# A change to a kernel

A Trainium2 kernel in raw Bass. Each change is traced through the code before it is run; then its result is given, and at the end why.

## The inputs

From the reference program:

~~~python
kernel_name = 'mk_cond_seq_d2_seqx_r4_374a93'
~~~

The reference program's inputs, by name, type and shape:

~~~text
x: float32 [16, 256, 256]
cond_1024: float32 [16, 256]
mask_BxS_bf0: bool [16, 256]
L0_cond_Wqkv: float32 [256, 768]
L0_cond_Wproj: float32 [256, 256]
L0_cond_bproj: float32 [256]
L0_cond_W1: float32 [256, 1024]
L0_cond_b1: float32 [1024]
L0_cond_W2: float32 [1024, 256]
L0_cond_b2: float32 [256]
L0_cond_g1: float32 [256]
L0_cond_be1: float32 [256]
L0_cond_g2: float32 [256]
L0_cond_be2: float32 [256]
L0_cond_Wada: float32 [256, 1536]
L0_cond_bada: float32 [1536]
L1_cond_w_adaln1: float32 [512, 256]
L1_cond_b_adaln1: float32 [512]
L1_cond_w_adaln2: float32 [512, 256]
L1_cond_b_adaln2: float32 [512]
L1_cond_wq: float32 [256, 256]
L1_cond_bq: float32 [256]
L1_cond_wk: float32 [256, 256]
L1_cond_bk: float32 [256]
L1_cond_wv: float32 [256, 256]
L1_cond_bv: float32 [256]
L1_cond_wo: float32 [256, 256]
L1_cond_bo: float32 [256]
L1_cond_w1: float32 [1024, 256]
L1_cond_b1: float32 [1024]
L1_cond_w2: float32 [256, 1024]
L1_cond_b2: float32 [256]
~~~

## The kernel

This version passes the check below. Parts that the changes do not touch are left out, as marked.

~~~python
import concourse.bass as bass
from concourse import mybir
from contextlib import ExitStack
LAYERS, B, T, D = 2, 16, 256, 256
H, HD = 16, 16
F = 4 * D
P = 128
NF, NM, NT = D // P, F // P, T // P
EPS = 1e-5
SCALE = HD ** -0.5
BIG = -1e30
GROUP = 4
NG = H // GROUP
SLOTS = H // 2
SBUFS = 4
LAG = 6
ROW_MASK, ROW_MAX, ROWS = 3 * HD, 3 * HD + 1, 3 * HD + 3
COLS, _at = {}, 0
# ... lines 19 to 21 left out
    COLS[_name] = (_at, _n)
    _at += _n
NCOLS = _at
A1, B1, G1, GB1, A2, B2, G2, GB2 = range(8)
class Step:
    def __init__(self, const, reg=None, stride=0):
        self.const, self.reg, self.stride = const, reg, stride
    def __sub__(self, k):
        return Step(self.const - k, self.reg, self.stride)
    def within(self, n):
        return self.reg is not None or 0 <= self.const < n
    def mod(self, m):
        return self.const % m
    def half(self):
        return Step(self.const // 2, self.reg, self.stride // 2)
    def count(self, each, plus=0):
        v = self.const * each + plus
        if self.reg is not None:
            return self.reg * (self.stride * each) + v
        return v if v > 0 else None
def wait(eng, sem, value):
    if value is not None:
        eng.wait_ge(sem, value)
# ... lines 45 to 49 left out
    last = n + stages - 1
    first = stages - 1
# ... lines 52 to 58 left out
        yield Step(t)
def head_place(h):
# ... lines 61 to 67 stand in the diff
    with ExitStack() as ctx:
        def sb(name, shape, dt=fp32):
            return ctx.enter_context(nc.sbuf_tensor(name, shape, dt))
        def bank(name):
            return ctx.enter_context(nc.psum_tensor(name, [P, 512], fp32))
# ... lines 73 to 96 stand in the diff
        probs = sb("probs", [P, 8, 512])
        stats = sb("stats", [P, 2, NT, 6])
# ... lines 99 to 125 stand in the diff
        half_power = sb("half_power", [P, CT])
        q_dram = nc.dram_tensor("q_dram", (2, 2, P, NF * T), fp32, kind="Internal").ap()
        k_dram = nc.dram_tensor("k_dram", (2, 2, P, NF * T), fp32, kind="Internal").ap()
        mask_dram = nc.dram_tensor("mask_dram", (B, T), fp32, kind="Internal").ap()
        s_bank = [bank(f"s_bank{i}") for i in range(2)]
        st_bank = [bank(f"st_bank{i}") for i in range(2)]
        o_bank = [bank(f"o_bank{i}") for i in range(2)]
        g_bank = [bank(f"g_bank{i}") for i in range(2)]
# ... lines 134 to 139 stand in the diff
        vones_set = sem("vones_set")
        chain = sem("chain")
        expneg = sem("expneg")
        silu_ready = sem("silu_ready")
        mods_ready = sem("mods_ready")
        setup_done = sem("setup_done")
        maskf_ready = sem("maskf_ready")
        mask_stored = sem("mask_stored")
# ... lines 148 to 151 left out
        m_shifted = sem("m_shifted")
        mv_ready = sem("mv_ready")
# ... lines 154 to 159 stand in the diff
        v_ready = sem("v_ready")
        q_hi = sem("q_hi")
        k_hi = sem("k_hi")
        q_lo = sem("q_lo")
        k_lo = sem("k_lo")
        v_copied = sem("v_copied")
        q_stored = sem("q_stored")
# ... lines 167 to 176 left out
        negmaxT_copied = sem("negmaxT_copied")
        st_ready = sem("st_ready")
        exp_done = sem("exp_done")
        pv_done = sem("pv_done")
        o_copied = sem("o_copied")
        oT_ready = sem("oT_ready")
# ... lines 183 to 189 stand in the diff
        x_added = sem("x_added")
        m_stats = sem("m_stats")
        m_mv = sem("m_mv")
# ... lines 193 to 201 stand in the diff
        m_added = sem("m_added")
# ... lines 203 to 209 stand in the diff
        def xrows(b, tiles, first=0):
            at = b.count(NT * D, first * D)
            return x_sb[:, bass.ds(0 if at is None else at, tiles * D)]
        def in_layer(layer, b):
# ... lines 214 to 222 stand in the diff
            for i in range(4):
# ... lines 224 to 246 stand in the diff
                c, a = t - 3, t - 1
                if c.within(B):
# ... lines 249 to 254 left out
                if a.within(B):
# ... lines 256 to 273 left out
                    for half in (0, 1):
# ... lines 275 to 277 left out
                        sp.dma_start(dst[0:HD], src[0]).then_inc(stack_loaded[par], 16)
                        sp.dma_start(dst[HD:3 * HD], src).then_inc(stack_loaded[par], 16)
# ... lines 280 to 285 left out
                                .then_inc(mask_loaded[par], 16)
            for layer in range(LAYERS):
# ... lines 288 to 296 stand in the diff
                             x_sb[:, bass.ds(i * (CT * D), CT * D)].rearrange("p (t d) -> p t d", d=D))\
                    .then_inc(out_stored, 16)
            sp.wait_ge(out_stored, 16 * NCH)
        @block.tensor
        def _(pe):
            mm, transpose = nc.tensor.matmul, nc.tensor.transpose
            pe.wait_ge(vec_loaded, 16 * VEC_LOADS)
# ... lines 304 to 328 stand in the diff
                which = USES[at][1]
                for back in range(1, 6 * len(USES)):
                    ago, pos = divmod(at - back, len(USES))
                    user, its, behind, emptied, each = USES[pos]
                    when = t - (behind - ago)
                    if its == which and when.within(B):
                        g = in_layer(layer, when)
                        pe.wait_ge(emptied, g.count(each, 1 if user == "oT0" else each))
                        return g_bank[which]
                return g_bank[which]
# ... lines 339 to 387 left out
            def step(layer, t):
                a, b, c, d = t - 1, t - 2, t - 3, t - 4
                ga, gb, gc, gd = (in_layer(layer, s) for s in (a, b, c, d))
                for s in range(H):
# ... lines 392 to 405 left out
                    if s == 1 and c.within(B):
                        pe.wait_ge(negmax_ready, gc.count(1, 1))
                        bank = take(layer, t, "negmaxT")
                        for i in range(NT):
                            src = negmax[:, gc.mod(2), i].bitcast(fp32).rearrange("p a b s -> p (a b s)")
                            last = transpose(bank[0:32, i * P:(i + 1) * P], src, ident[:])
                        last.then_inc(negmaxT_ready, 1)
# ... lines 413 to 433 stand in the diff
                            pe.wait_ge(o_copied, gd.count(NG, NG))
                        bank = take(layer, t, f"oT{i}")
# ... lines 436 to 438 left out
                        last.then_inc(oT_ready, 1)
                    if s == 10 and c.within(B):
                        attend(layer, gc, 0)
                    if s == 11 and d.within(B):
                        pe.wait_ge(attn_ready, gd.count(2, 2))
                        bank = take(layer, t, "attnT")
                        for f in range(NF):
                            for i in range(NT):
                                last = transpose(bank[:, f * T + i * P:f * T + (i + 1) * P],
# ... lines 448 to 459 stand in the diff
                    if s == 15 and d.within(B):
                        pe.wait_ge(y_copied, gd.count(1, 1))
                        bank = take(layer, t, "yT")
                        for i in range(NT):
                            for f in range(NF):
# ... lines 465 to 476 stand in the diff
                ga, gb, gc = (s - (-NCH * layer) for s in (a, b, c))
# ... lines 478 to 484 stand in the diff
                        last.then_inc(m_xT, 1)
                for m in range(NM):
                    if m == NM // 2 and c.within(NCH):
                        pe.wait_ge(m_ycopied, gc.count(2, 2))
                        for i in range(2):
                            wait(pe, m_added, gc.count(2))
# ... lines 491 to 495 left out
                            last.then_inc(m_yT, 1)
                    if b.within(NCH):
# ... lines 498 to 521 stand in the diff
        @block.scalar
# ... lines 523 to 531 stand in the diff
                ga, gc, gd = (in_layer(layer, s) for s in (a, c, d))
                def exponentials(g, h):
                    act.wait_ge(st_ready, g.count(H, h + 1))
                    wait(act, pv_done, g.count(NG, h // GROUP - 1))
# ... lines 536 to 538 left out
                def outputs(g, r):
                    act.wait_ge(pv_done, g.count(NG, r + 1))
                    if r == 0:
                        wait(act, oT_ready, g.count(2, -2))
                    activation(o_sb[:, g.mod(2), r, :], o_bank[r % 2][:, 0:T], ACT.Copy).then_inc(o_copied, 1)
                def high(ready, done, stored, bank, split, first):
                    act.wait_ge(ready, ga.count(1, 1))
                    wait(act, stored, ga.count(16))
                    if layer == 0:
                        activation(split[:, 0], bank[:].rearrange("p (f n) -> p f n", f=NF), ACT.Copy)\
                            .then_inc(done, 1)
                    else:
                        for f in range(NF):
                            last = activation(split[:, 0, f], bank[:, f * T:(f + 1) * T], ACT.Identity,
                                              bias=cols[:, cq + first + f:cq + first + f + 1])
                        last.then_inc(done, 1)
                for s in range(H):
                    if s < LAG and d.within(B):
                        exponentials(gd, s + H - LAG)
                    if s >= LAG and c.within(B):
                        exponentials(gc, s - LAG)
# ... lines 560 to 597 stand in the diff
                        for f in range(NF):
                            last = activation(y_sb[:, f], g_bank[0][:, f * T:(f + 1) * T], ACT.Identity,
                                              scale=tab(layer, G1, f, d), bias=tab(layer, GB1, f, d))
                        last.then_inc(y_copied, 1)
                    if s == 14 and c.within(B):
                        outputs(gc, 1)
            def mlp_step(layer, t):
                a, b = t, t - 1
                ga, gb = (s - (-NCH * layer) for s in (a, b))
                def modulate(dst, src, f, scale, shift, chunk):
                    for k in range(2):
                        batch = Step(chunk.const * 2 + k, chunk.reg, chunk.stride * 2)
                        last = activation(dst[:, k * T:(k + 1) * T], src[:, k * T:(k + 1) * T], ACT.Identity,
                                          scale=tab(layer, scale, f, batch), bias=tab(layer, shift, f, batch))
                    return last
                if a.within(NCH):
# ... lines 614 to 627 stand in the diff
                        if f == 0:
# ... lines 629 to 637 stand in the diff
                for t in steps(act, NCH, 3, 2):
                    mlp_step(layer, t)
        @block.vector
        def _(dve):
            v = nc.vector
            links = [0]
            def link(ins):
# ... lines 645 to 660 stand in the diff
                assert have == n
# ... lines 662 to 670 stand in the diff
            for first, ka, kb, kg, kgb, g, be, bias in ((0, A1, B1, G1, GB1, "g1", "be1", "bproj"),
                                                        (3, A2, B2, G2, GB2, "g2", "be2", "b2_0")):
# ... lines 673 to 712 left out
            def step(layer, t):
                n, a, b, d = t, t - 1, t - 2, t - 4
                gn, ga, gb, gd = (in_layer(layer, s) for s in (n, a, b, d))
                for s in range(H):
                    if b.within(B):
                        if s == 0:
                            wait(dve, negmax_ready, gb.count(1, -1))
                        dve.wait_ge(s_ready, gb.count(H, s + 1))
# ... lines 721 to 724 left out
                        else:
# ... lines 726 to 734 stand in the diff
                            dve.wait_ge(x_loaded[n.const // 4], 16)
                        elif layer == 0 and n.const == 4:
# ... lines 737 to 740 left out
                    if s == 12 and n.within(B):
                        wait(dve, xT_ready, gn.count(1, -1))
# ... lines 743 to 776 left out
                if d.within(B):
                    dve.wait_ge(yT_ready, gd.count(1, 1))
# ... lines 779 to 786 stand in the diff
                    statistics(rows, CT, stats_m[:, ga.mod(2)], mv_m[:, ga.mod(2)], m_stats, m_mv, ga,
                               (m_xn, ga.count(1, -1)))
# ... lines 789 to 794 stand in the diff
                        dve.wait_ge(m_yT, gc.count(2, i + 1))
                        rows = xrows(b, 2, 2 * i)
                        v.tensor_tensor(rows, g_bank[i][:], rows, ALU.add).then_inc(m_added, 1)
# ... lines 798 to 807 stand in the diff
        def _(pool):
            g_ = nc.gpsimd
            g_.memset(half_power[:], -0.5).then_inc(power_set, 1)
            pool.wait_ge(power_set, 1)
            def inverse_deviation(dst, var, tiles, shifted, g, done):
                g_.tensor_scalar(dst, var, EPS, 1.0, ALU.add, ALU.mult).then_inc(shifted, 1)
# ... lines 814 to 820 stand in the diff
            def mlp_step(layer, t):
                if t.within(NCH):
                    g = t - (-NCH * layer)
                    wait_apart(pool, m_mv, g.count(1, 1), pool_passed)
# ... lines 825 to 831 stand in the diff
                for t in steps(pool, NCH, 3, 2):
                    mlp_step(layer, t)
def kernel(**inputs):
# ... lines 835 to 838 left out
    def rows(w):
        return np.ascontiguousarray(w.reshape(-1, P, w.shape[1]).transpose(1, 0, 2))
    def columns(v):
        return v.reshape(-1, P).T
    order = np.array([((4 * t + i) * 2 + par) * HD + d
                      for t in range(NF) for par in range(2) for d in range(HD) for i in range(4)])
    wqkv0 = a["L0_cond_Wqkv"]
    q0, k0, v0 = wqkv0[:, 0:D], wqkv0[:, D:2 * D], wqkv0[:, 2 * D:]
    q1, k1, v1 = a["L1_cond_wq"].T, a["L1_cond_wk"].T, a["L1_cond_wv"].T
# ... lines 848 to 853 left out
    mask_words[:, :, 0] = a["mask_BxS_bf0"].view(np.uint8)
    arrays = {
# ... lines 856 to 864 stand in the diff
        "ada1_in": rows(np.concatenate([a["L1_cond_w_adaln1"].T, a["L1_cond_w_adaln2"].T], axis=1)),
# ... lines 866 to 879 left out
~~~

## The check

Each version is built for the chip and then run in the instruction-level simulator with its race detector on. The run must end, and the outputs must be finite and agree with the reference within bounds. A version can fail by a data race, a semaphore race, a deadlock, NaN or inf, wrong values, a read of memory that it has not written, or a refusal by the build. The simulator fills memory that was never written with NaN and refuses most reads of bytes that still belong to an earlier tile. The race detector takes semaphore waits and drains, with what follows from them, as order. Queue order serves between TensorE's matmuls and transposes, except in the row-tile case below; on another engine it does not order a compute instruction's write after an earlier compute instruction's read, whatever the distance. It also counts as data races, when nothing orders them, two engines on one PSUM bank and 32-partition quadrant, reads included; two matmuls from different row tiles of one tiling mode into one bank and quadrant; and two Pool instructions in which different Q7 cores both read or both write the same 16 partitions, the cores being counted from each operand's start partition. A wait on an engine's compute instruction covers its earlier compute instructions. Most reads of SBUF or PSUM bytes last written under another tensor's name are refused, padding included.

## Change 1, to the kernel above

~~~diff
--- before.py
+++ after.py
@@ -61,7 +61,7 @@
     pair, parity = h // 2, h % 2
     tile, i = pair // 4, pair % 4
     return 64 * parity, i * NF + tile
-def build(nc, x_in, cond_in, mask_in, wqkv_in, wproj_in, w1_in, w2_in, ada0_in, ada1_in, cols_in, ident_in,
+def build(nc, x_in, cond_in, mask_in, wa_in, w1_in, w2_in, ada0_in, ada1_in, cols_in, ident_in,
           tri_in, out):
     fp32, f32r, bf16 = mybir.dt.float32, mybir.dt.float32r, mybir.dt.bfloat16
     ALU, ACT, AX = mybir.AluOpType, mybir.ActivationFunctionType, mybir.AxisListType
@@ -73,24 +73,14 @@
         def sem(name):
             return ctx.enter_context(nc.semaphore(name))
         x_sb = sb("x_sb", [P, B * NT * D])
-        wqkv = sb("wqkv", [P, LAYERS, NF, 3 * D])
-        wproj = sb("wproj", [P, LAYERS, NF, D])
-        w1 = sb("w1", [P, NF, F])
-        w2 = sb("w2", [P, NM, D])
+        wa = sb("wa", [P, 2, NF, 4 * D], f32r)
+        wm_raw = sb("wm_raw", [P, NF * F + NM * D])
         cols = sb("cols", [P, NCOLS])
         ident = sb("ident", [P, P])
         ident16 = sb("ident16", [P, P], bf16)
-        tri = sb("tri", [P, P])
         tri16 = sb("tri16", [P, P], bf16)
-        cond = sb("cond", [P, NF, B])
-        silu = sb("silu", [P, NF, B])
-        sig = sb("sig", [P, NF, B])
-        mod0 = sb("mod0", [P, 6 * NF, B])
-        mod1 = sb("mod1", [P, 4 * NF, B])
         bfold = sb("bfold", [P, NF])
         table = [sb(f"table{l}", [P, 8 * NF * B]) for l in range(LAYERS)]
-        mask_int = sb("mask_int", [B, T], mybir.dt.int32)
-        maskf = sb("maskf", [B, T], f32r)
         q_stack = sb("q_stack", [P, SBUFS, SLOTS, T], f32r)
         k_stack = sb("k_stack", [P, SBUFS, SLOTS, T], f32r)
         v_sb = sb("v_sb", [P, SBUFS, NT, H, 32])
@@ -99,27 +89,47 @@
         mv = sb("mv", [P, 2, NT, 2])
         rstd = sb("rstd", [P, 2, NT])
         xn = sb("xn", [P, 2, NT, D])
-        xmT = sb("xmT", [P, 2, NF, T])
-        q_split = sb("q_split", [P, 2, NF, T], f32r)
-        k_split = sb("k_split", [P, 2, NF, T], f32r)
+        xm_full = sb("xm_full", [P, NF, T])
+        xmT = sb("xmT", [P, 2, 2, NF, T], f32r)
+        qk_split = sb("qk_split", [P, 2, 2, NF, T], f32r)
+        q_split, k_split = qk_split[:, 0], qk_split[:, 1]
         maxima = sb("maxima", [P, 2, H, 3])
         negmax = sb("negmax", [P, 2, NT, 2, 2, SLOTS], f32r)
         negmaxT = sb("negmaxT", [32, 2, T], f32r)
         o_sb = sb("o_sb", [P, 2, NG, T])
         rsum = sb("rsum", [P, 2, H])
         attn = sb("attn", [P, 2, NT, D])
-        attnT = sb("attnT", [P, NF, T])
+        attnT = sb("attnT", [P, 2, NF, T], f32r)
         y_sb = sb("y_sb", [P, NF, T])
-        ada0 = probs[:].rearrange("p a n -> p (a n)")[:, 0:NF * 6 * D].rearrange("p (f n) -> p f n", f=NF)
-        ada1 = o_sb[:].rearrange("p a g n -> p (a g n)").rearrange("p (f n) -> p f n", f=NF)
-        hT = probs
         CH = 2 * T
         CT = CH // P
-        xn_m = o_sb[:].rearrange("p a g n -> p (a g n)").rearrange("p (a t n) -> p a t n", a=2, t=CT)
-        xmT_m = v_sb[:].rearrange("p a t h n -> p (a t h n)")[:, 0:2 * NF * CH]\
-            .rearrange("p (a f n) -> p a f n", a=2, f=NF)
-        y_m = v_sb[:].rearrange("p a t h n -> p (a t h n)")[:, 2 * NF * CH:4 * NF * CH]\
-            .rearrange("p (a f n) -> p a f n", a=2, f=NF)
+        v_flat = v_sb[:].rearrange("p a t h n -> p (a t h n)")
+        o_flat = o_sb[:].rearrange("p a g n -> p (a g n)")
+        maskf = attnT[0:B, 0, 0]
+        attn_flat = attn[:].rearrange("p a t n -> p (a t n)")
+        at = 0
+        def in_attn(kinds):
+            nonlocal at
+            at += kinds * B
+            return attn_flat[:, at - kinds * B:at].rearrange("p (j b) -> p j b", b=B)
+        cond, silu, sig, mod0, mod1 = (in_attn(n) for n in (NF, NF, NF, 6 * NF, 4 * NF))
+        tri = attn_flat[:, at:at + P]
+        mask_int = attn_flat[0:B, at + P:at + P + T].bitcast(mybir.dt.int32)
+        ada0 = wm_raw[:, 0:NF * 6 * D].rearrange("p (f n) -> p f n", f=NF)
+        ada1 = probs[:].rearrange("p a n -> p (a n)")[:, 0:NF * 4 * D].rearrange("p (f n) -> p f n", f=NF)
+        wa_raw = [w[:, 0:NF * 4 * D].rearrange("p (f n) -> p f n", f=NF) for w in (o_flat, v_flat)]
+        wo_raw = y_sb[:]
+        w1_raw = wm_raw[:, 0:NF * F].rearrange("p (f n) -> p f n", f=NF)
+        w2_raw = wm_raw[:, NF * F:].rearrange("p (m n) -> p m n", m=NM)
+        q_flat = q_stack[:].rearrange("p a s n -> p (a s n)")
+        w1 = q_flat[:, 0:2 * NF * F].rearrange("p (a f n) -> p a f n", a=2, f=NF)
+        w2 = q_flat[:, 2 * NF * F:].rearrange("p (a m n) -> p a m n", a=2, m=NM)
+        hT = k_stack[:].rearrange("p a s n -> p (a s n)").rearrange("p (a m n) -> p a m n", a=2, m=NM)
+        h_full = probs[:, 0:2]
+        xm_full_m = probs[:, 2:4]
+        y_m = probs[:, 4:8].rearrange("p (a f) n -> p a f n", a=2)
+        xn_m = o_flat.rearrange("p (a t n) -> p a t n", a=2, t=CT)
+        xmT_m = qk_split[:].rearrange("p c a f n -> p (c a f n)").rearrange("p (a f n) -> p a f n", a=2, f=NF)
         stats_m = sb("stats_m", [P, 2, CT, 6])
         mv_m = sb("mv_m", [P, 2, CT, 2])
         rstd_m = sb("rstd_m", [P, 2, CT])
@@ -134,6 +144,10 @@
         vec_loaded = sem("vec_loaded")
         x_loaded = [sem(f"x_loaded{i}") for i in range(4)]
         wa_loaded = sem("wa_loaded")
+        wo_loaded = sem("wo_loaded")
+        wa_split = sem("wa_split")
+        wa_high, w_high = sem("wa_high"), sem("w_high")
+        w_split = sem("w_split")
         wm_loaded = sem("wm_loaded")
         ones_set = sem("ones_set")
         rows_set = sem("rows_set")
@@ -154,6 +168,7 @@
         rstd_ready = sem("rstd_ready")
         xn_ready = sem("xn_ready")
         xT_ready = sem("xT_ready")
+        xm_high = sem("xm_high")
         xmT_ready = sem("xmT_ready")
         q_ready = sem("q_ready")
         k_ready = sem("k_ready")
@@ -183,7 +198,8 @@
         rsum_ready = sem("rsum_ready")
         attn_ready = sem("attn_ready")
         attnT_ready = sem("attnT_ready")
-        attnT_copied = sem("attnT_copied")
+        attnT_hi = sem("attnT_hi")
+        attnT_lo = sem("attnT_lo")
         proj_ready = sem("proj_ready")
         y_copied = sem("y_copied")
         yT_ready = sem("yT_ready")
@@ -193,9 +209,12 @@
         m_rstd = sem("m_rstd")
         m_xn = sem("m_xn")
         m_xT = sem("m_xT")
+        m_xhigh = sem("m_xhigh")
         m_xmT = sem("m_xmT")
         m_h = sem("m_h")
         m_gelu = sem("m_gelu")
+        m_hhigh = sem("m_hhigh")
+        m_hT = sem("m_hT")
         m_y = sem("m_y")
         m_ycopied = sem("m_ycopied")
         m_yT = sem("m_yT")
@@ -203,7 +222,7 @@
         out_stored = sem("out_stored")
         block = ctx.enter_context(nc.Block())
         NCH = B * T // CH
-        VEC_LOADS, STACK_LOADS = 8, 8
+        VEC_LOADS, STACK_LOADS = 7, 8
         def tab(layer, kind, f, b):
             at = b.count(1, (kind * NF + f) * B)
             return table[layer][:, bass.ds(0 if at is None else at, 1)]
@@ -214,9 +233,8 @@
             return b - (-B * layer)
         @block.sync
         def _(sp):
-            for dst, src in [(ident[:], ident_in), (cols[:], cols_in), (cond[:], cond_in), (mask_int[:], mask_in),
-                             (tri[:], tri_in), (ada0[:, 0], ada0_in[:, 0]), (ada0[:, 1], ada0_in[:, 1]),
-                             (ada1, ada1_in)]:
+            for dst, src in [(ident[:], ident_in), (cols[:], cols_in), (cond, cond_in), (mask_int, mask_in),
+                             (tri, tri_in), (ada0, ada0_in), (ada1, ada1_in)]:
                 sp.dma_start(dst, src).then_inc(vec_loaded, 16)
             n = B * NT // 4
             xt = x_in.rearrange("(t p) d -> p t d", p=P)
@@ -224,23 +242,23 @@
                 sp.dma_start(x_sb[:, i * n * D:(i + 1) * n * D].rearrange("p (t d) -> p t d", d=D),
                              xt[:, i * n:(i + 1) * n, :]).then_inc(x_loaded[i], 16)
                 if i == 0:
-                    for l in range(LAYERS):
-                        sp.dma_start(wqkv[:, l], wqkv_in[l]).then_inc(wa_loaded, 16)
-                        sp.dma_start(wproj[:, l], wproj_in[l]).then_inc(wa_loaded, 16)
-            sp.wait_ge(ones_set, 2)
-            ones = q_split[:].rearrange("p a f n -> p (a f n)").bitcast(fp32)
-            zeros = k_split[:].rearrange("p a f n -> p (a f n)").bitcast(fp32)
-            for p in (0, 64):
-                qs = q_stack[:].rearrange("p a s n -> p (a s n)").bitcast(fp32)
-                ks = k_stack[:].rearrange("p a s n -> p (a s n)").bitcast(fp32)
-                sp.dma_start(qs[p + ROW_MASK:p + ROW_MASK + 1, :], ones[0:8, :]).then_inc(rows_set, 16)
-                sp.dma_start(ks[p + ROW_MAX:p + ROW_MAX + 2, :], ones[0:16, :]).then_inc(rows_set, 16)
-                sp.dma_start(ks[p + ROW_MASK:p + ROW_MASK + 1, :], zeros[0:8, :]).then_inc(rows_set, 16)
+                    sp.dma_start(wa_raw[0], wa_in[0]).then_inc(wa_loaded, 16)
+                    sp.dma_start(wo_raw, wa_in[1][:, :, 3 * D:]).then_inc(wo_loaded, 16)
+            def constant_rows(layer):
+                sp.wait_ge(ones_set, 2 * (layer + 1))
+                ones, zeros = (x.rearrange("p a f n -> p (a f n)").bitcast(fp32) for x in (q_split, k_split))
+                for p in (0, 64):
+                    qs, ks = (x[:].rearrange("p a s n -> p (a s n)").bitcast(fp32) for x in (q_stack, k_stack))
+                    sp.dma_start(qs[p + ROW_MASK:p + ROW_MASK + 1, :], ones[0:8, :]).then_inc(rows_set, 16)
+                    sp.dma_start(ks[p + ROW_MAX:p + ROW_MAX + 2, :], ones[0:16, :]).then_inc(rows_set, 16)
+                    sp.dma_start(ks[p + ROW_MASK:p + ROW_MASK + 1, :], zeros[0:8, :]).then_inc(rows_set, 16)
+            constant_rows(0)
             sp.wait_ge(maskf_ready, 1)
-            sp.dma_start(mask_dram, maskf[:].bitcast(fp32)).then_inc(mask_stored, 16)
-            sp.dma_start(w1[:], w1_in[0]).then_inc(wm_loaded, 16)
-            sp.dma_start(w2[:], w2_in[0]).then_inc(wm_loaded, 16)
+            sp.dma_start(mask_dram, maskf.bitcast(fp32)).then_inc(mask_stored, 16)
             sp.wait_ge(mask_stored, 16)
+            sp.wait_ge(mods_ready, 1)
+            sp.dma_start(w1_raw, w1_in[0]).then_inc(wm_loaded, 16)
+            sp.dma_start(w2_raw, w2_in[0]).then_inc(wm_loaded, 16)
             def when(sem, value):
                 wait_apart(sp, sem, value, sp_passed)
             def step(layer, t):
@@ -288,9 +306,12 @@
                 for t in steps(sp, B, 5, 4):
                     step(layer, t)
                 if layer == 0:
-                    sp.wait_ge(m_y, 2 * NCH)
-                    sp.dma_start(w1[:], w1_in[1]).then_inc(wm_loaded, 16)
-                    sp.dma_start(w2[:], w2_in[1]).then_inc(wm_loaded, 16)
+                    sp.wait_ge(pv_done, NG * B)
+                    sp.dma_start(wa_raw[1], wa_in[1]).then_inc(wa_loaded, 16)
+                    sp.wait_ge(w_split, 2 * NM)
+                    sp.dma_start(w1_raw, w1_in[1]).then_inc(wm_loaded, 16)
+                    sp.dma_start(w2_raw, w2_in[1]).then_inc(wm_loaded, 16)
+                    constant_rows(1)
             with sp.Fori(0, NCH) as i:
                 when(m_added, i * 2 + (2 * NCH + 2))
                 sp.dma_start(out.rearrange("(c t p) d -> p c t d", p=P, t=CT)[:, bass.ds(i, 1)].squeeze(1),
@@ -304,25 +325,29 @@
             pe.wait_ge(silu_ready, 1)
             for j in range(6 * NF):
                 for f in range(NF):
-                    mm(g_bank[0][:, j * B:(j + 1) * B], ada0[:, f, j * P:(j + 1) * P], silu[:, f, :],
+                    mm(g_bank[0][:, j * B:(j + 1) * B], ada0[:, f, j * P:(j + 1) * P], silu[:, f],
                        start=(f == 0), stop=(f == NF - 1))
             for j in range(4 * NF):
                 for f in range(NF):
-                    mm(g_bank[1][:, j * B:(j + 1) * B], ada1[:, f, j * P:(j + 1) * P], cond[:, f, :],
+                    mm(g_bank[1][:, j * B:(j + 1) * B], ada1[:, f, j * P:(j + 1) * P], cond[:, f],
                        start=(f == 0), stop=(f == NF - 1))
-            pe.wait_ge(wa_loaded, 16 * 2 * LAYERS)
+            pe.wait_ge(wo_loaded, 16)
             c0 = COLS["bv"][0]
             for m in range(NF):
                 for f in range(NF):
-                    last = mm(o_bank[0][:, m:m + 1], wproj[:, 1, f, m * P:(m + 1) * P], cols[:, c0 + f:c0 + f + 1],
+                    last = mm(o_bank[0][:, m:m + 1], wo_raw[:, f, m * P:(m + 1) * P], cols[:, c0 + f:c0 + f + 1],
                               start=(f == 0), stop=(f == NF - 1))
             last.then_inc(mods_ready, 1)
             pe.wait_ge(setup_done, 1)
-            pe.wait_ge(rows_set, 96)
-            pe.wait_ge(vones_set, 1)
-            USES = [("xT", 0, 1, xmT_ready, 1), ("negmaxT", 1, 3, negmaxT_copied, 1), ("q", 0, 1, q_lo, 1),
+            TERMS = [(0, 0), (1, 0), (0, 1)]
+            def product(dst, weights, rows, f, tiles):
+                for n, (i, j) in enumerate(TERMS):
+                    last = mm(dst, weights[i], rows[j], start=(f == 0 and n == 0),
+                              stop=(f == tiles - 1 and n == len(TERMS) - 1))
+                return last
+            USES = [("xT", 0, 1, xm_high, 1), ("negmaxT", 1, 3, negmaxT_copied, 1), ("q", 0, 1, q_lo, 1),
                     ("k", 1, 1, k_lo, 1), ("v", 0, 1, v_copied, 1), ("oT0", 1, 4, attn_ready, 2),
-                    ("oT1", 0, 4, attn_ready, 2), ("attnT", 1, 4, attnT_copied, 1), ("proj", 0, 4, y_copied, 1),
+                    ("oT1", 0, 4, attn_ready, 2), ("attnT", 1, 4, attnT_lo, 1), ("proj", 0, 4, y_copied, 1),
                     ("yT", 1, 4, x_added, 1)]
             def take(layer, t, name):
                 at = [u[0] for u in USES].index(name)
@@ -413,21 +438,23 @@
                     if s == 2:
                         if d.within(B):
                             attend(layer, gd, 2)
-                        if a.within(B):
-                            pe.wait_ge(xmT_ready, ga.count(1, 1))
-                            project(layer, take(layer, t, "q"), ga, 0).then_inc(q_ready, 1)
-                    if s == 4 and a.within(B):
-                        project(layer, take(layer, t, "k"), ga, D).then_inc(k_ready, 1)
+                    if s == 3 and a.within(B):
+                        pe.wait_ge(xmT_ready, ga.count(1, 1))
+                        pe.wait_ge(wa_split, layer + 1)
+                        project(take(layer, t, "q"), ga, 0).then_inc(q_ready, 1)
+                    if s == 5 and a.within(B):
+                        project(take(layer, t, "k"), ga, D).then_inc(k_ready, 1)
                     if s == 6:
                         if d.within(B):
                             attend(layer, gd, 3)
-                        if a.within(B):
-                            bank = take(layer, t, "v")
-                            for i in range(NT):
-                                for f in range(NF):
-                                    last = mm(bank[:, i * D:(i + 1) * D], xmT[:, ga.mod(2), f, i * P:(i + 1) * P],
-                                              wqkv[:, layer, f, 2 * D:3 * D], start=(f == 0), stop=(f == NF - 1))
-                            last.then_inc(v_ready, 1)
+                    if s == 7 and a.within(B):
+                        bank = take(layer, t, "v")
+                        for i in range(NT):
+                            for f in range(NF):
+                                last = product(bank[:, i * D:(i + 1) * D],
+                                               [xmT[:, ga.mod(2), e, f, i * P:(i + 1) * P] for e in range(2)],
+                                               [wa[:, e, f, 2 * D:3 * D] for e in range(2)], f, NF)
+                        last.then_inc(v_ready, 1)
                     if s in (8, 9) and d.within(B):
                         i = s - 8
                         if i == 0:
@@ -448,12 +475,13 @@
                                                  attn[:, gd.mod(2), i, f * P:(f + 1) * P], ident[:])
                         last.then_inc(attnT_ready, 1)
                     if s == 13 and d.within(B):
-                        pe.wait_ge(attnT_copied, gd.count(1, 1))
+                        pe.wait_ge(attnT_lo, gd.count(1, 1))
                         bank = take(layer, t, "proj")
                         for m in range(NF):
+                            at = 3 * D + m * P
                             for f in range(NF):
-                                last = mm(bank[:, m * T:(m + 1) * T], wproj[:, layer, f, m * P:(m + 1) * P],
-                                          attnT[:, f, :], start=(f == 0), stop=(f == NF - 1))
+                                last = product(bank[:, m * T:(m + 1) * T], [wa[:, e, f, at:at + P] for e in range(2)],
+                                               [attnT[:, e, f, :] for e in range(2)], f, NF)
                         last.then_inc(proj_ready, 1)
                     if s == 14 and c.within(B):
                         attend(layer, gc, 1)
@@ -465,12 +493,12 @@
                                 last = transpose(bank[:, i * D + f * P:i * D + (f + 1) * P],
                                                  y_sb[:, f, i * P:(i + 1) * P], ident[:])
                         last.then_inc(yT_ready, 1)
-            def project(layer, bank, g, first):
+            def project(bank, g, first):
                 for m in range(NF):
+                    at = first + m * P
                     for f in range(NF):
-                        last = mm(bank[:, m * T:(m + 1) * T],
-                                  wqkv[:, layer, f, first + m * P:first + (m + 1) * P],
-                                  xmT[:, g.mod(2), f, :], start=(f == 0), stop=(f == NF - 1))
+                        last = product(bank[:, m * T:(m + 1) * T], [wa[:, e, f, at:at + P] for e in range(2)],
+                                       [xmT[:, g.mod(2), e, f, :] for e in range(2)], f, NF)
                 return last
             def mlp_step(layer, t):
                 a, b, c = t, t - 1, t - 2
@@ -478,7 +506,7 @@
                 if a.within(NCH):
                     pe.wait_ge(m_xn, ga.count(1, 1))
                     for f in range(NF):
-                        wait(pe, m_xmT, ga.count(2, f - 1))
+                        wait(pe, m_xhigh, ga.count(2, f - 1))
                         for i in range(CT):
                             last = transpose(s_bank[f][:, i * P:(i + 1) * P],
                                              xn_m[:, ga.mod(2), i, f * P:(f + 1) * P], ident[:])
@@ -498,24 +526,29 @@
                         if m == 0:
                             pe.wait_ge(m_xmT, gb.count(2, 2))
                         wait(pe, m_gelu, gb.count(NM, m - 1))
+                        if b.reg is None and b.const == 0:
+                            pe.wait_ge(w_split, 2 * NM * layer + m + 1)
                         for f in range(NF):
-                            last = mm(st_bank[m % 2][:, :], w1[:, f, m * P:(m + 1) * P], xmT_m[:, gb.mod(2), f, :],
-                                      start=(f == 0), stop=(f == NF - 1))
+                            last = product(st_bank[m % 2][:, :], [w1[:, e, f, m * P:(m + 1) * P] for e in range(2)],
+                                           [xmT_m[:, e, f, :] for e in range(2)], f, NF)
                         last.then_inc(m_h, 1)
                 if b.within(NCH):
                     for o in range(NF):
                         wait(pe, m_ycopied, gb.count(2, o - 1))
                         for m in range(NM):
                             if o == 0:
-                                pe.wait_ge(m_gelu, gb.count(NM, m + 1))
-                            last = mm(o_bank[o][:, :], w2[:, m, o * P:(o + 1) * P], hT[:, m, :],
-                                      start=(m == 0), stop=(m == NM - 1))
+                                pe.wait_ge(m_hT, gb.count(NM, m + 1))
+                                if b.reg is None and b.const == 0:
+                                    pe.wait_ge(w_split, 2 * NM * layer + NM + m + 1)
+                            last = product(o_bank[o][:, :], [w2[:, e, m, o * P:(o + 1) * P] for e in range(2)],
+                                           [hT[:, e, m, :] for e in range(2)], m, NM)
                         last.then_inc(m_y, 1)
             for layer in range(LAYERS):
+                pe.wait_ge(rows_set, 96 * (layer + 1))
+                pe.wait_ge(vones_set, layer + 1)
                 for t in steps(pe, B, 5, 4):
                     step(layer, t)
                 pe.wait_ge(x_added, B * (layer + 1))
-                pe.wait_ge(wm_loaded, 32 * (layer + 1))
                 for t in steps(pe, NCH, 3, 2):
                     mlp_step(layer, t)
                 pe.wait_ge(m_added, 2 * NCH * (layer + 1))
@@ -523,9 +556,9 @@
         def _(act):
             activation = nc.scalar.activation
             act.wait_ge(vec_loaded, 16 * VEC_LOADS)
-            activation(sig[:], cond[:], ACT.Exp, scale=-1.0).then_inc(expneg, 1)
+            activation(sig, cond, ACT.Exp, scale=-1.0).then_inc(expneg, 1)
             act.wait_ge(setup_done, 1)
-            act.wait_ge(rows_set, 96)
+            act.wait_ge(mask_stored, 16)
             cq = COLS["bqk"][0]
             def step(layer, t):
                 a, c, d = t - 1, t - 3, t - 4
@@ -560,38 +593,38 @@
                     if s == 0 and a.within(B):
                         act.wait_ge(xT_ready, ga.count(1, 1))
                         wait(act, v_ready, ga.count(1, -1))
-                        for f in range(NF):
-                            last = activation(xmT[:, ga.mod(2), f], g_bank[0][:, f * T:(f + 1) * T], ACT.Identity,
-                                              scale=tab(layer, A1, f, a), bias=tab(layer, B1, f, a))
-                        last.then_inc(xmT_ready, 1)
+                        wait(act, xmT_ready, ga.count(1))
+                        for dst in (xm_full, xmT[:, ga.mod(2), 0]):
+                            for f in range(NF):
+                                last = activation(dst[:, f], g_bank[0][:, f * T:(f + 1) * T], ACT.Identity,
+                                                  scale=tab(layer, A1, f, a), bias=tab(layer, B1, f, a))
+                        last.then_inc(xm_high, 1)
                     if s == 1 and c.within(B):
                         act.wait_ge(negmaxT_ready, gc.count(1, 1))
                         wait(act, max_loaded[gc.mod(2)], gc.half().count(32))
                         activation(negmaxT[:, gc.mod(2), :], g_bank[1][0:32, 0:T], ACT.Copy)\
                             .then_inc(negmaxT_copied, 1)
-                    if s == 2:
-                        if d.within(B):
-                            outputs(gd, 2)
-                        if a.within(B):
-                            high(q_ready, q_hi, q_stored, g_bank[0], q_split, 0)
-                    if s == 4 and a.within(B):
+                    if s == 2 and d.within(B):
+                        outputs(gd, 2)
+                    if s == 3 and a.within(B):
+                        high(q_ready, q_hi, q_stored, g_bank[0], q_split, 0)
+                    if s == 5 and a.within(B):
                         high(k_ready, k_hi, k_stored, g_bank[1], k_split, NF)
-                    if s == 6:
-                        if d.within(B):
-                            outputs(gd, 3)
-                        if a.within(B):
-                            act.wait_ge(v_ready, ga.count(1, 1))
-                            wait(act, pv_done, ga.count(NG, NG - SBUFS * NG))
-                            activation(v_sb[:, ga.mod(SBUFS), :, :, 0:HD],
-                                       g_bank[0][:].rearrange("p (i h d) -> p i h d", i=NT, h=H), ACT.Copy)\
-                                .then_inc(v_copied, 1)
+                    if s == 6 and d.within(B):
+                        outputs(gd, 3)
+                    if s == 7 and a.within(B):
+                        act.wait_ge(v_ready, ga.count(1, 1))
+                        wait(act, pv_done, ga.count(NG, NG - SBUFS * NG))
+                        activation(v_sb[:, ga.mod(SBUFS), :, :, 0:HD],
+                                   g_bank[0][:].rearrange("p (i h d) -> p i h d", i=NT, h=H), ACT.Copy)\
+                            .then_inc(v_copied, 1)
                     if s == 10 and c.within(B):
                         outputs(gc, 0)
                     if s == 11 and d.within(B):
                         act.wait_ge(attnT_ready, gd.count(1, 1))
                         wait(act, proj_ready, gd.count(1))
-                        activation(attnT[:], g_bank[1][:].rearrange("p (f n) -> p f n", f=NF), ACT.Copy)\
-                            .then_inc(attnT_copied, 1)
+                        activation(attnT[:, 0], g_bank[1][:].rearrange("p (f n) -> p f n", f=NF), ACT.Copy)\
+                            .then_inc(attnT_hi, 1)
                     if s == 13 and d.within(B):
                         act.wait_ge(proj_ready, gd.count(1, 1))
                         wait(act, yT_ready, gd.count(1))
@@ -614,14 +647,16 @@
                     for f in range(NF):
                         act.wait_ge(m_xT, ga.count(2, f + 1))
                         if f == 0:
-                            wait(act, m_h, ga.count(NM, -NM))
-                        modulate(xmT_m[:, ga.mod(2), f], s_bank[f], f, A2, B2, a).then_inc(m_xmT, 1)
+                            wait(act, m_h, ga.count(NM))
+                        wait(act, m_xmT, ga.count(2, f - 1))
+                        modulate(xm_full_m[:, f], s_bank[f], f, A2, B2, a)
+                        modulate(xmT_m[:, 0, f], s_bank[f], f, A2, B2, a).then_inc(m_xhigh, 1)
                 if b.within(NCH):
                     cb = COLS[f"b1_{layer}"][0]
-                    wait(act, m_y, gb.count(2))
                     for m in range(NM):
                         act.wait_ge(m_h, gb.count(NM, m + 1))
-                        activation(hT[:, m, :], st_bank[m % 2][:, :], ACT.Gelu, bias=cols[:, cb + m:cb + m + 1])\
+                        wait(act, m_hT, gb.count(NM, m - 1))
+                        activation(h_full[:, m % 2], st_bank[m % 2][:, :], ACT.Gelu, bias=cols[:, cb + m:cb + m + 1])\
                             .then_inc(m_gelu, 1)
                     for f in range(NF):
                         act.wait_ge(m_y, gb.count(2, f + 1))
@@ -629,9 +664,11 @@
                             wait(act, m_yT, gb.count(2, -2))
                         modulate(y_m[:, gb.mod(2), f], o_bank[f], f, G2, GB2, b).then_inc(m_ycopied, 1)
             for layer in range(LAYERS):
+                act.wait_ge(rows_set, 96 * (layer + 1))
                 if layer:
                     act.wait_ge(m_yT, 2 * NCH * layer)
                     act.wait_ge(vones_set, layer + 1)
+                    act.wait_ge(m_hT, NM * NCH * layer)
                 for t in steps(act, B, 5, 4):
                     step(layer, t)
                 act.wait_ge(x_added, B * (layer + 1))
@@ -645,16 +682,34 @@
                 links[0] += 1
                 ins.then_inc(chain, 1)
                 dve.wait_ge(chain, links[0])
-            v.memset(q_split[:].bitcast(fp32), 1.0).then_inc(ones_set, 1)
-            v.memset(k_split[:].bitcast(fp32), 0.0).then_inc(ones_set, 1)
+            def ones_and_zeros():
+                v.memset(q_split.bitcast(fp32), 1.0).then_inc(ones_set, 1)
+                v.memset(k_split.bitcast(fp32), 0.0).then_inc(ones_set, 1)
+            def split(dst, src, high, last_high, low):
+                v.tensor_copy(dst[0], src).then_inc(high, 1)
+                dve.wait_ge(high, last_high)
+                v.tensor_tensor(dst[1], src, dst[0], ALU.subtract).then_inc(low, 1)
+            def split_attention_weights(layer):
+                dve.wait_ge(wa_loaded, 16 * (layer + 1))
+                split([wa[:, e] for e in range(2)], wa_raw[layer], wa_high, layer + 1, wa_split)
+            def split_mlp_weights(layer):
+                n = 2 * NM * layer
+                dve.wait_ge(wm_loaded, 32 * (layer + 1))
+                for m in range(NM):
+                    at = slice(m * P, (m + 1) * P)
+                    split([w1[:, e, :, at] for e in range(2)], w1_raw[:, :, at], w_high, n + m + 1, w_split)
+                for m in range(NM):
+                    split([w2[:, e, m] for e in range(2)], w2_raw[:, m], w_high, n + NM + m + 1, w_split)
+            ones_and_zeros()
+            split_attention_weights(0)
             dve.wait_ge(vec_loaded, 16 * VEC_LOADS)
             v.tensor_copy(ident16[:], ident[:])
-            v.tensor_copy(tri16[:], tri[:])
-            v.tensor_scalar(maskf[:], mask_int[:], BIG, None, ALU.mult).then_inc(maskf_ready, 1)
+            v.tensor_copy(tri16[:], tri)
+            v.tensor_scalar(maskf, mask_int, BIG, None, ALU.mult).then_inc(maskf_ready, 1)
             dve.wait_ge(expneg, 1)
-            link(v.tensor_scalar(sig[:], sig[:], 1.0, None, ALU.add))
-            link(v.reciprocal(sig[:], sig[:]))
-            v.tensor_tensor(silu[:], sig[:], cond[:], ALU.mult).then_inc(silu_ready, 1)
+            link(v.tensor_scalar(sig, sig, 1.0, None, ALU.add))
+            link(v.reciprocal(sig, sig))
+            v.tensor_tensor(silu, sig, cond, ALU.mult).then_inc(silu_ready, 1)
             dve.wait_ge(mods_ready, 1)
             def col(name, n):
                 first, have = COLS[name]
@@ -662,9 +717,9 @@
                 return cols[:, first:first + n].unsqueeze(2).to_broadcast((P, n, B))
             def kind(layer, k):
                 return table[layer][:, k * NF * B:(k + 1) * NF * B].rearrange("p (f b) -> p f b", f=NF)
-            link(v.tensor_tensor(mod0[:], g_bank[0][:, 0:6 * NF * B].rearrange("p (j b) -> p j b", b=B),
+            link(v.tensor_tensor(mod0, g_bank[0][:, 0:6 * NF * B].rearrange("p (j b) -> p j b", b=B),
                                  col("bada", 6 * NF), ALU.add))
-            link(v.tensor_tensor(mod1[:], g_bank[1][:, 0:4 * NF * B].rearrange("p (j b) -> p j b", b=B),
+            link(v.tensor_tensor(mod1, g_bank[1][:, 0:4 * NF * B].rearrange("p (j b) -> p j b", b=B),
                                  col("bada1", 4 * NF), ALU.add))
             c0 = COLS["bo"][0]
             link(v.tensor_tensor(bfold[:], o_bank[0][:, 0:NF], cols[:, c0:c0 + NF], ALU.add))
@@ -726,9 +781,13 @@
                             v.reduce_max(maxima[:, gb.mod(2), s, 0:2],
                                          s_bank[s % 2][:].rearrange("p (i n) -> p i n", n=T), AX.X)\
                                 .then_inc(max_done, 1)
-                    if s == 2 and a.within(B):
+                    if s == 3 and a.within(B):
                         low(layer, ga, q_hi, q_lo, g_bank[0], q_split, 0)
-                    if s == 4 and a.within(B):
+                    if s == 11 and d.within(B):
+                        dve.wait_ge(attnT_hi, gd.count(1, 1))
+                        v.tensor_tensor(attnT[:, 1], g_bank[1][:].rearrange("p (f n) -> p f n", f=NF), attnT[:, 0],
+                                        ALU.subtract).then_inc(attnT_lo, 1)
+                    if s == 5 and a.within(B):
                         low(layer, ga, k_hi, k_lo, g_bank[1], k_split, NF)
                     if s == 10 and n.within(B):
                         if n.reg is None:
@@ -779,8 +838,8 @@
                     rows = xrows(d, NT)
                     v.tensor_tensor(rows, g_bank[1][:], rows, ALU.add).then_inc(x_added, 1)
             def mlp_step(layer, t):
-                a, c = t, t - 2
-                ga, gc = (s - (-NCH * layer) for s in (a, c))
+                a, h, c = t, t - 1, t - 2
+                ga, gh, gc = (s - (-NCH * layer) for s in (a, h, c))
                 if a.within(NCH):
                     b = Step(a.const * 2, a.reg, a.stride * 2)
                     rows = xrows(b, CT)
@@ -789,6 +848,22 @@
                     wait(dve, m_xT, ga.count(2, -2))
                     normalise(rows, CT, xn_m[:, ga.mod(2)], mv_m[:, ga.mod(2)], rstd_m[:, ga.mod(2)], m_rstd, m_xn,
                               ga)
+                    for f in range(NF):
+                        dve.wait_ge(m_xhigh, ga.count(2, f + 1))
+                        v.tensor_tensor(xmT_m[:, 1, f], xm_full_m[:, f], xmT_m[:, 0, f], ALU.subtract)\
+                            .then_inc(m_xmT, 1)
+                if t.const == 0 and t.reg is None:
+                    split_mlp_weights(layer)
+                    if layer == 0:
+                        split_attention_weights(1)
+                if h.within(NCH):
+                    for m in range(NM):
+                        dve.wait_ge(m_gelu, gh.count(NM, m + 1))
+                        if m == 0:
+                            wait(dve, m_y, gh.count(2))
+                        v.tensor_copy(hT[:, 0, m], h_full[:, m % 2]).then_inc(m_hhigh, 1)
+                        dve.wait_ge(m_hhigh, gh.count(NM, m + 1))
+                        v.tensor_tensor(hT[:, 1, m], h_full[:, m % 2], hT[:, 0, m], ALU.subtract).then_inc(m_hT, 1)
                 if c.within(NCH):
                     b = Step(c.const * 2, c.reg, c.stride * 2)
                     for i in range(2):
@@ -798,10 +873,11 @@
             for layer in range(LAYERS):
                 if layer:
                     dve.wait_ge(m_added, 2 * NCH * layer)
+                    ones_and_zeros()
                 for t in steps(dve, B, 5, 4):
                     step(layer, t)
                 dve.wait_ge(x_added, B * (layer + 1))
-                dve.wait_ge(oT_ready, 2 * B * (layer + 1))
+                dve.wait_ge(st_ready, B * H * (layer + 1))
                 for t in steps(dve, NCH, 3, 2):
                     mlp_step(layer, t)
         @block.gpsimd
@@ -814,7 +890,12 @@
                 pool.wait_ge(shifted, g.count(1, 1))
                 g_.tensor_tensor(dst, dst, half_power[:, 0:tiles], ALU.pow).then_inc(done, 1)
             def step(layer, t):
-                n, gn = t, in_layer(layer, t)
+                n, a = t, t - 1
+                gn, ga = in_layer(layer, n), in_layer(layer, a)
+                if a.within(B):
+                    pool.wait_ge(xm_high, ga.count(1, 1))
+                    g_.tensor_tensor(xmT[:, ga.mod(2), 1], xm_full[:], xmT[:, ga.mod(2), 0], ALU.subtract)\
+                        .then_inc(xmT_ready, 1)
                 if n.within(B):
                     wait_apart(pool, mv_ready, gn.count(1, 1), pool_passed)
                     inverse_deviation(rstd[:, gn.mod(2)], mv[:, gn.mod(2), :, 1], NT, var_shifted, gn, rstd_ready)
@@ -825,7 +906,7 @@
                     inverse_deviation(rstd_m[:, g.mod(2)], mv_m[:, g.mod(2), :, 1], CT, m_shifted, g, m_rstd)
             for layer in range(LAYERS):
                 if layer:
-                    pool.wait_ge(m_yT, 2 * NCH * layer)
+                    pool.wait_ge(wa_split, 2)
                 g_.memset(v_sb[:, :, :, :, HD:32], 1.0).then_inc(vones_set, 1)
                 for t in steps(pool, B, 5, 4):
                     step(layer, t)
@@ -856,9 +937,8 @@
         "x_in": a["x"].reshape(B * T, D),
         "cond_in": rows(a["cond_1024"].T),
         "mask_in": mask_words.view(np.int32)[:, :, 0],
-        "wqkv_in": np.stack([rows(np.concatenate([q0[:, order], k0[:, order], v0], axis=1)),
-                             rows(np.concatenate([q1[:, order], k1[:, order], v1], axis=1))]),
-        "wproj_in": np.stack([rows(a["L0_cond_Wproj"]), rows(a["L1_cond_wo"].T)]),
+        "wa_in": np.stack([rows(np.concatenate([q0[:, order], k0[:, order], v0, a["L0_cond_Wproj"]], axis=1)),
+                           rows(np.concatenate([q1[:, order], k1[:, order], v1, a["L1_cond_wo"].T], axis=1))]),
         "w1_in": np.stack([rows(a["L0_cond_W1"]), rows(a["L1_cond_w1"].T)]),
         "w2_in": np.stack([rows(a["L0_cond_W2"]), rows(a["L1_cond_w2"].T)]),
         "ada0_in": rows(a["L0_cond_Wada"]),
~~~

### Trace

1. Hunks in order.
 - Signature: `wa_in` replaces `wqkv_in` and `wproj_in`.
 - Buffers: `wa`, `wm_raw`, `xm_full`, doubled `xmT` and `attnT`, `qk_split`. Views into `attn`, `probs`, `o_sb`, `v_sb`, `y_sb`, `q_stack` and `k_stack` carry setup data and MLP data.
 - Semaphores: `wo_loaded`, `wa_split`, `wa_high`, `w_high`, `w_split`, `xm_high`, `attnT_hi/lo`, `m_xhigh`, `m_hhigh`, `m_hT`. `VEC_LOADS` is 7.
 - Sync: new loads, `constant_rows` per layer, layer 1 reloads.
 - Tensor: three-term `product`; q, k, v moved to s = 3, 5, 7; new waits.
 - Scalar: `xm_full` plus high part; attention copies at 3, 5, 7; MLP waits changed; gelu goes to `h_full`.
 - Vector: splits, `attnT` low at s = 11, MLP low parts, layer waits.
 - Pool: low part of `xmT`; layer 1 waits `wa_split`.
 - Host arrays: `wa_in` stacked.

2. Space, in bytes per partition. `x_sb` 32768, `wa` 16384, `wm_raw` 16384, the identity and tri tiles 1024, tables and `bfold` 2056, the stacks 65536, `v_sb` 16384, `probs` 16384, statistics 144, `xn` 4096, `xm_full` 2048, `xmT` 8192, `qk_split` 8192, `maxima` 384, `negmax` 512, `negmaxT` 2048, `o_sb` 8192, `rsum` 128, `attn` 4096, `attnT` 4096, `y_sb` 2048, MLP statistics and `half_power` 304. The sum is 211400, plus `cols`, whose length is partly hidden (about 60 columns, 240 bytes). 208 KiB is 212992. It appears to fit, by a little over 1 KiB.

3. View sizes, in words. `ada0` 3072 of 4096 in `wm_raw`; `ada1` 2048 of 4096; `wa_raw` 2048 in `o_sb` (2048) and `v_sb` (4096). `in_attn` uses 26*16 = 416, tri ends at 544, mask at 800, of 1024. `w1` and `w2` need 4096 each, which is `q_stack`'s 8192. `hT` is 2*8*512 = 8192. All are inside, and each alias is a view of the same tensor, so names agree.

4. Is setup data overwritten early? `w1_raw` lands on `ada0` after `sp.wait_ge(mods_ready, 1)`, which the tensor engine raises after its ada matmuls. `wa_raw[0]` in `o_sb` is read by the vector engine before `setup_done`, and scalar waits on that before writing `o_sb`. `maskf` lies in `attnT`; `act.wait_ge(mask_stored, 16)` closes it.

5. Attention, first trip, batch 0. Scalar writes `xm_full`, then the high part, and raises `xm_high`. Pool waits for it, subtracts, raises `xmT_ready`. The next batch's `wait(act, xmT_ready, ga.count(1))` protects `xm_full`, and `v_ready` protects the older `xmT` slot. Pool takes the low part of t-1 before the deviation of t, and nothing in t-1 needs batch t's deviation, so no cycle arises there.

6. g_bank[1] at s = 11: scalar reads it, raises `attnT_hi`, vector waits, reads, raises `attnT_lo`; the `attnT` entry of `USES` now names `attnT_lo`. The two readers are ordered, so no bank conflict. Whether the vector engine computes `attn` before this wait lies in left-out lines (743 to 776); no verdict rests on that.

7. Does the MLP overwrite live data on entry? Vector waits `st_ready` = 256 for layer 0, so the tensor engine's reads of both stacks are over. `xn_m` lies on `o_sb`: the last `yT_ready` follows the oT transposes in matmul program order, and the Trainium skill's TensorE page says matmuls complete in that order. Closed. Layer 1 weights: `wa_raw[1]` loads after `pv_done` = 64 into `v_sb`, and Pool waits `wa_split` 2 before its memset.

8. MLP slots. Formerly `xmT_m` had two chunk slots and scalar waited `ga.count(NM, -NM)`. Now the axis of two is high and low, so there is one chunk slot, and the line is `wait(act, m_h, ga.count(NM))`. Can that value be reached at the point where scalar waits?
 - t = 0, ga = 0: count gives 0, so None, no wait. Scalar modulates chunk 0; `b` is -1, no gelu.
 - t = 1, ga = 1: scalar enters the `a` block first, passes `m_xT` >= 3, then at f = 0 waits `m_h` >= 8.

9. Who raises `m_h` to 8? The tensor engine at t = 1, with b = 0 and gb = 0. It waits `m_xmT` >= 2, which chunk 0 supplied, and `w_split`. Then `wait(pe, m_gelu, gb.count(NM, m - 1))`: m = 0 gives -1, none; m = 1 gives 0, none; m = 2 gives 1. So `m_h` reaches 2 and the tensor engine stops for `m_gelu` >= 1.

10. Who raises `m_gelu` to 1? Only scalar's `activation(h_full[:, m % 2], ...)` in `if b.within(NCH)`, with b = t - 1 = 0 at t = 1. In the program it stands after the `a` block of the same t, where scalar waits for `m_h` >= 8. Could it have been issued at t = 0? There b = -1 and `within` is false. Scalar's instruction stream is in order, so the wait blocks everything behind it.

11. Is there another source? `m_h` is raised once per m, only by the tensor engine; `m_gelu` only by scalar. Two st_bank buffers allow just two m_h before a gelu. Vector's `m_hT` chain waits on `m_gelu` too, so it adds no progress. The cycle is scalar waits m_h 8, tensor waits m_gelu 1. The old value, 8*(1-1) = 0, gave no wait at t = 1.

12. Later trips would repeat it: t = 3 would need `m_h` 24 while the gelus of chunk 2 stand behind the wait. Neither engine reaches them.

13. Remaining MLP waits, briefly. `wait(act, m_xmT, ga.count(2, f - 1))` protects `xm_full_m[:, f]`. `wait(act, m_hT, gb.count(NM, m - 1))` protects the two `h_full` slots. `wait(dve, m_y, gh.count(2))` protects the single `hT` and asks for the previous chunk only, whose work vector has already done. These close. Layer 1's `act.wait_ge(m_hT, NM * NCH * layer)` covers vector's reads of `probs`.

14. Weighing. No unordered access was found before the MLP; space is tight but appears to fit; one attention order is hidden. The MLP cycle holds on every schedule, at the second trip of layer 0, between scalar and tensor. The forecast is a hang.

Verdict before the run: it deadlocks (chance of passing: 3 in 100).

### Result

The version deadlocked.

~~~text
DeadlockException: Deadlock detected!
simulate(): machine quiescent with 17 timeline(s) still parked — deadlock:
  core 0 I-10581: parked on SemWait { wait: SyncWait { sync_type: semaphore, id: 177, ant_name: Some("m_xhigh"), wait_mode: sem_ge_imm, wait_value: Some(3), wait_reg: None }, receive_overhead_ns: 7 }
  core 0 I-12306: parked on SemWait { wait: SyncWait { sync_type: semaphore, id: 173, ant_name: Some("m_mv"), wait_mode: sem_ge_reg, wait_value: None, wait_reg: Some("Pool_tmp_12303") }, receive_overhead_ns: 8 }
  core 0 I-327: parked on SemWait { wait: SyncWait { sync_type: semaphore, id: 112, ant_name: Some("ones_set"), wait_mode: sem_ge_imm, wait_value: Some(4), wait_reg: None }, receive_overhead_ns: 0 }
[cut]
~~~

## Trying a fix

Steps 8 to 10 found it. The printed part, which is cut, shows vector parked on `m_xhigh` 3, chunk 1's first high part, behind scalar's wait for `m_h` 8; Pool's `m_mv` and sync's `ones_set` 4 follow. `xmT_m` needs a second chunk slot; `xmT`, idle in the MLP, fits exactly.

~~~diff
--- before.py
+++ after.py
@@ -130,5 +130,6 @@
         y_m = probs[:, 4:8].rearrange("p (a f) n -> p a f n", a=2)
         xn_m = o_flat.rearrange("p (a t n) -> p a t n", a=2, t=CT)
-        xmT_m = qk_split[:].rearrange("p c a f n -> p (c a f n)").rearrange("p (a f n) -> p a f n", a=2, f=NF)
+        xmT_m = [w[:].rearrange("p c a f n -> p (c a f n)").rearrange("p (a f n) -> p a f n", a=2, f=NF)
+                 for w in (qk_split, xmT)]
         stats_m = sb("stats_m", [P, 2, CT, 6])
         mv_m = sb("mv_m", [P, 2, CT, 2])
@@ -531,5 +532,5 @@
                         for f in range(NF):
                             last = product(st_bank[m % 2][:, :], [w1[:, e, f, m * P:(m + 1) * P] for e in range(2)],
-                                           [xmT_m[:, e, f, :] for e in range(2)], f, NF)
+                                           [xmT_m[gb.mod(2)][:, e, f, :] for e in range(2)], f, NF)
                         last.then_inc(m_h, 1)
                 if b.within(NCH):
@@ -648,8 +649,8 @@
                         act.wait_ge(m_xT, ga.count(2, f + 1))
                         if f == 0:
-                            wait(act, m_h, ga.count(NM))
+                            wait(act, m_h, ga.count(NM, -NM))
                         wait(act, m_xmT, ga.count(2, f - 1))
                         modulate(xm_full_m[:, f], s_bank[f], f, A2, B2, a)
-                        modulate(xmT_m[:, 0, f], s_bank[f], f, A2, B2, a).then_inc(m_xhigh, 1)
+                        modulate(xmT_m[ga.mod(2)][:, 0, f], s_bank[f], f, A2, B2, a).then_inc(m_xhigh, 1)
                 if b.within(NCH):
                     cb = COLS[f"b1_{layer}"][0]
@@ -851,5 +852,6 @@
                     for f in range(NF):
                         dve.wait_ge(m_xhigh, ga.count(2, f + 1))
-                        v.tensor_tensor(xmT_m[:, 1, f], xm_full_m[:, f], xmT_m[:, 0, f], ALU.subtract)\
+                        v.tensor_tensor(xmT_m[ga.mod(2)][:, 1, f], xm_full_m[:, f], xmT_m[ga.mod(2)][:, 0, f],
+                                        ALU.subtract)\
                             .then_inc(m_xmT, 1)
                 if t.const == 0 and t.reg is None:
~~~

At t = 1 of layer 0 scalar now has no `m_h` wait in its `a` block; at t = 2 it asks there for 8, whose gelus it issued at t = 1. Both slots hold 2048 words in existing tensors, so no space is added. Attention's reads of `xmT` precede `x_added`, and layer 1 rewrites it only after `m_yT`. The remaining risk is a fault in the MLP or in layer 1 that the hang hid, hidden lines included. Chance of passing: 80 in 100.

The patched version passed the check.

The run confirms that all chunks of both layers finish with correct values and no race; the patched version was not run on a chip. It cures the fault: chunks alternate between two slots, and the high and low parts stay. It gives up the single-tensor layout, since `xmT` now carries MLP data too. "`xmT_m` needs a second chunk slot" is too strong: the code does not exclude a single slot under another program order.

## Why change 1 failed

A wait blocks what follows it in its engine's program, and the code puts scalar's gelus of chunk 0 behind its wait for `m_h` 8. Before the change, two chunk slots let scalar wait only for the chunk before last, whose gelus it had already issued. A chip would hang too, since the Trainium skill's "Debugging Trainium Hangs" names an unsatisfiable set of semaphore waits as a cause.

The trace in hindsight. The forecast was right, by the right ring; steps 8 to 10 decided it. The run got past the build, which settles the space doubt of steps 2 and 14. Step 13 holds for the `m_hT` wait: the patched version keeps the order of scalar's and vector's blocks, and the wait is met there. To step 11 the message adds that vector stops at `m_xhigh`, before it reaches its wait on `m_gelu`. Step 6 left the place of `attn` to hidden lines, and the pass of the patched version shows no fault there.

To carry over. When the count that a wait asks for rises, as when a buffer goes from two slots to one, follow through every engine the work that must meet it, and check that none of that work stands behind the same wait in its engine's program.
